# A change to a kernel

A Trainium2 kernel in raw Bass. Each change is traced through the code before it is run; then its result is given, and at the end why.

## The inputs

From the reference program:

~~~python
kernel_name = 'mk_adaln_ffn_d1_seqx_r4_1817b6'
~~~

The reference program's inputs, by name, type and shape:

~~~text
x: float32 [8, 256, 1024]
itok_B_0_7: int32 [8]
L0_cond_W: float32 [1024, 1024]
L0_cond_Wr: float32 [8, 1024]
L0_cond_A: float32 [8, 16, 1024]
L0_cond_B: float32 [8, 1024, 16]
L0_ffn_weight: float32 [1024, 1024]
L0_ffn_bias: float32 [1024]
L0_ffn_centroids: float32 [64, 1024]
L0_ffn_assignments: int32 [1024]
~~~

## The kernel

This version passes the check below. Parts that the changes do not touch are left out, as marked.

~~~python
from contextlib import ExitStack
import concourse.bass as bass
from concourse import mybir
ALU = mybir.AluOpType
ACT = mybir.ActivationFunctionType
AX_X = mybir.AxisListType.X
F32 = mybir.dt.float32
F32R = mybir.dt.float32r
BF16 = mybir.dt.bfloat16
I32 = mybir.dt.int32
U32 = mybir.dt.uint32
P = 128
HALF = 512
LANG_BIAS = 5.0
SCALING = 2.0
THRESHOLD = 0.01
TEMPERATURE = 0.1
NB, S, D, O, FO = 8, 256, 1024, 1024, 1024
E, R, C = 8, 16, 64
ER = E * R
NT = NB * S // P
NPAIR = NT // 2
KD = D // P
KO = O // P
KG = KD + 1
KH = KD // 2
AW = ER + E
AWG = AW + C
A1 = (HALF - C) // 2
A2 = (HALF - A1) // 2
PIECES = 4
JP = KO // PIECES
NQ = 4
STEPS = [(0, 1), (1, 2), (2, 3), (3, 4), (4, 6), (6, 8)]
R11, R21, R22, T1, T2, T3, T4 = range(7)
S1, S2, S3, S4 = range(4)
ROUTER_STEPS = 11
SOFT_STEPS = 7
WARM_UP = 19
BANK_G = [3, 2]
BANK_AW = [0, 4]
BANK_HGT = 6
BANK_X, BANK_Y, BANK_V, BANK_W = range(4)
def adaln_ffn_kernel(nc, x, xt, ids, w9, wq, awt, v1, v2, bias, assign, out):
    x_t = x.rearrange("b s d -> (b s) d")
    out_t = out.rearrange("b s d -> (b s) d")
    with ExitStack() as ctx:
        def sb(name, shape, dt, stack=ctx):
            return stack.enter_context(nc.sbuf_tensor(name, shape, dt))
        def sb_split(name, shape, stack=ctx):
            with nc.sbuf_tensor(name + "_raw", shape, F32) as raw:
                pass
            return raw, sb(name + "_lo", shape, F32R, stack)
        def sem(name):
            return ctx.enter_context(nc.semaphore(name))
        ident = sb("ident", [P, P], F32)
        gb_hi = sb("gb_hi", [P, C], F32R)
        gb_lo = sb("gb_lo", [P, C], F32R)
        onehot_a = sb("onehot_a", [C, FO], BF16)
        iota8 = sb("iota8", [P, E], F32)
        pidx = sb("pidx", [P, 1], F32)
        lang_bias = sb("lang_bias", [P, NB, E], F32)
        ones_b = sb("ones_b", [P, P], BF16)
        hit_sum = sb("hit_sum", [P, 2, C], F32)
        hit_b = sb("hit_b", [P, 2, C], BF16)
        csel = sb("csel", [C, P], BF16)
        qsel = sb("qsel", [P, NT], F32)
        rl = sb("rl", [P, 2, E], F32)
        m8 = sb("m8", [P, 2, 8], F32)
        idx8 = sb("idx8", [P, 2, 8], U32)
        diff = sb("diff", [P, 2], F32)
        e2 = sb("e2", [P, 2], F32)
        den = sb("den", [P, 2], F32)
        wts = sb("wts", [P, 2, 2], F32)
        pick = sb("pick", [P, 2, 2, E], F32)
        gates = sb("gates", [P, 2, E], F32)
        hg = sb("hg", [P, 2, ER], F32)
        mx = sb("mx", [P, 2], F32)
        negb = sb("negb", [P, 2], F32)
        ex = sb("ex", [P, 2, C], F32)
        esum = sb("esum", [P, 2], F32)
        rsum = sb("rsum", [P, 2], F32)
        hits = sb("hits", [P, 2, C], F32)
        ids_raw = sb("ids_raw", [P, NB], I32)
        hgt_hi = sb("hgt_hi", [P, 2 * P], F32R)
        hgt_lo = sb("hgt_lo", [P, 2 * P], F32R)
        with ExitStack() as early:
            as_raw = sb("as_raw", [C, FO], I32, early)
            as_neg = sb("as_neg", [C, FO], F32, early)
        hgt_all = sb("hgt_all", [P, NT * P], F32)
        gop_raw, gop_lo = sb_split("gop", [P, 7, KH, HALF])
        gop_hi_r = sb("gop_hi_r", [P, 3, KH, HALF], F32R)
        with ExitStack() as first_sweep:
            vt1_raw, vt1_lo = sb_split("vt1", [P, KO, HALF], first_sweep)
            vt1_hi = sb("vt1_hi", [P, KO, HALF], F32R, first_sweep)
        gop_hi_t = sb("gop_hi_t", [P, 4, KH, HALF], F32R)
        gb3_raw, gb3_lo = sb_split("gb3", [P, 3, HALF])
        with ExitStack() as early:
            awt_raw = sb("awt_raw", [P, KD, AW], F32, early)
        gb3_hi = sb("gb3_hi", [P, 3, HALF], F32R)
        with ExitStack() as first_blocks:
            wq_raw, wq_lo = sb_split("wq", [P, KO, NQ * P], first_blocks)
            pad0 = sb("pad0", [P, KO * (4 * A2 - NQ * P)], F32, first_blocks)
            wq_hi = sb("wq_hi", [P, KO, NQ * P], F32R, first_blocks)
        with ExitStack() as sweeps:
            vt2_raw, vt2_lo = sb_split("vt2", [P, KO, 4 * A2], sweeps)
            vt2_hi = sb("vt2_hi", [P, KO, 4 * A2], F32R, sweeps)
            aw_hi = sb("aw_hi", [P, KD, AWG], F32R, sweeps)
            aw_lo = sb("aw_lo", [P, KD, AWG], F32R, sweeps)
            w_hi, w_lo, w_in_place = [], [], []
            for b in range(2):
                w_hi.append(sb(f"w{b}_hi", [P, KO, P], F32R, sweeps))
                raw, lo = sb_split(f"w{b}", [P, KO, P], sweeps)
                w_in_place.append(raw)
                w_lo.append(lo)
            xt_raw, xt_lo, wraw = [], [], []
            for b in range(2):
                raw, lo = sb_split(f"xt{b}", [P, KD, P], sweeps)
                xt_raw.append(raw)
                xt_lo.append(lo)
            with ExitStack() as early:
                wraw = [sb(f"wraw{b}", [P, KO, P], F32, early) for b in range(2)]
            xt_hi = [sb(f"xt{b}_hi", [P, KD, P], F32R, sweeps) for b in range(2)]
        sl_s_hi = sb("sl_s_hi", [P, 4, KH, P], F32R)
        sl_s_lo = sb("sl_s_lo", [P, 4, KH, P], F32R)
        u = sb("u", [P, 4, HALF], F32)
        nat = [[sb(f"nat{s}{c}", [P, D], F32) for c in range(2)] if s == 0 else
               [sb(f"nat{s}0", [P, D], F32)] for s in range(2)]
        bias_row = sb("bias_row", [P, FO], F32)
        mask_row = sb("mask_row", [P, FO], BF16)
        hgm_hi = [sb(f"hgm{b}_hi", [P, 2 * P], F32R) for b in range(2)]
        hgm_lo = [sb(f"hgm{b}_lo", [P, 2 * P], F32R) for b in range(2)]
        pad1 = sb("pad1", [P, 2 * KD * AWG - 1024 - 512 - 1024], F32)
        sl_a_hi = sb("sl_a_hi", [P, KD, P], F32R)
        sl_a_lo = sb("sl_a_lo", [P, KD, P], F32R)
        sl_22_hi = sb("sl_22_hi", [P, KH, P], F32R)
        sl_22_lo = sb("sl_22_lo", [P, KH, P], F32R)
        nat[1].append(sb("nat11", [P, D], F32))
        pad2 = sb("pad2", [P, 2, KD, P], F32)
        s_raw = sb("s_raw", [P, 4, KH, P], F32)
        ps = ctx.enter_context(nc.psum_tensor("ps", [P, 8, HALF], F32))
        def ps_aw(n):
            at = BANK_AW[n % 2]
            return ps[:, at:at + 2, :]
        ps_hgt = ps[:, BANK_HGT, 0:2 * P]
        wq_landed = [sem(f"wq_landed{p}") for p in range(len(STEPS))]
        wq_hi_done = sem("wq_hi_done")
        wq_split = sem("wq_split")
        v1_landed = [sem(f"v1_landed{p}") for p in range(len(STEPS))]
        v2_landed = [sem(f"v2_landed{p}") for p in range(PIECES)]
        v1_hi = sem("v1_hi")
        v1_split = sem("v1_split")
        v2_hi = sem("v2_hi")
        v2_split = sem("v2_split")
        awt_landed = sem("awt_landed")
        awt_hi = sem("awt_hi")
        awt_split = sem("awt_split")
        ids_landed = sem("ids_landed")
        assign_landed = sem("assign_landed")
        bias_landed = sem("bias_landed")
        w_landed = [sem(f"w_landed{b}") for b in range(2)]
        w_hi_done = sem("w_hi_done")
        w_split = sem("w_split")
        xt_landed = [sem(f"xt_landed{c}") for c in range(2)]
        xt_hi_done = [sem(f"xt_hi_done{c}") for c in range(2)]
        xt_split = [sem(f"xt_split{c}") for c in range(2)]
        nat_landed = [[sem(f"nat_landed{s}{c}") for c in range(2)] for s in range(2)]
        out_stored = [[sem(f"out_stored{s}{c}") for c in range(2)] for s in range(2)]
        const_ready = sem("const_ready")
        setup_step = sem("setup_step")
        g_ready = sem("g_ready")
        g_evicted = sem("g_evicted")
        cent_split = sem("cent_split")
        t_step = sem("t_step")
        t_made = sem("t_made")
        r_hi = sem("r_hi")
        t_hi = sem("t_hi")
        gop_split = sem("gop_split")
        gbd_made = sem("gbd_made")
        gb3_hi_done = sem("gb3_hi_done")
        gb3_split = sem("gb3_split")
        aw_ready = [sem(f"aw_ready{c}") for c in range(2)]
        router = sem("router")
        e2_ready = sem("e2_ready")
        gates_ready = sem("gates_ready")
        hg_ready = sem("hg_ready")
        hgt_ready = sem("hgt_ready")
        hgt_stored = sem("hgt_stored")
        hgt_hi_done = sem("hgt_hi_done")
        hgt_split = sem("hgt_split")
        logits_ready = sem("logits_ready")
        soft = sem("soft")
        exp_done = sem("exp_done")
        hit_ready = sem("hit_ready")
        count_ready = sem("count_ready")
        csel_ready = sem("csel_ready")
        mask_ready = sem("mask_ready")
        mask_done = sem("mask_done")
        bias_masked = sem("bias_masked")
        l1_used = sem("l1_used")
        l22_used = sem("l22_used")
        s_step = sem("s_step")
        s_made = sem("s_made")
        sa_hi = sem("sa_hi")
        sa_split = sem("sa_split")
        s22_hi = sem("s22_hi")
        s22_split = sem("s22_split")
        ss_hi = sem("ss_hi")
        ss_split = sem("ss_split")
        hgm_hi_done = sem("hgm_hi_done")
        hgm_split = sem("hgm_split")
        x_bank = sem("x_bank")
        y_bank = sem("y_bank")
        v_bank = sem("v_bank")
        w_bank = sem("w_bank")
        p1_kept = sem("p1_kept")
        u2_kept = sem("u2_kept")
        u3_kept = sem("u3_kept")
        p5_kept = sem("p5_kept")
        sum11 = sem("sum11")
        sum12 = sem("sum12")
        sum21 = sem("sum21")
        sum22 = sem("sum22")
        based = [sem(f"based{c}") for c in range(2)]
        masked = [sem(f"masked{c}") for c in range(2)]
        result = [sem(f"result{c}") for c in range(2)]
        block = ctx.enter_context(nc.Block())
        W9 = list(range(KG)) + list(range(1, KG)) + [0]
        def w_count(q):
            return q - NQ + 1
        def bank_of(m):
            return NQ + m if m < NQ else BANK_G[(m + 1) % 2]
        def blocks_before(q):
            return q + 1 if q < KG else KG + 2 * (q - KG) + 2
        def chunk_number(n, c):
            return KG + 2 * n + c + 1
        @block.sync
        def _(sp):
            def flat(tile):
                return tile.rearrange("p k t -> p (k t)")
            def load_w(q):
                b = q % 2
                if q <= KG:
                    if q >= NQ + 2:
                        sp.wait_ge(w_split, w_count(q - 2))
                    sp.dma_start(flat(wraw[b][:]), w9[W9[q]]).then_inc(w_landed[b], 16)
                else:
                    sp.wait_ge(g_ready, blocks_before(q - 2))
                    sp.dma_start(flat(w_in_place[b][:]), w9[W9[q]]).then_inc(w_landed[b], 16)
            def load_xt(c, tile):
                sp.dma_start(flat(xt_raw[c][:]), xt[tile]).then_inc(xt_landed[c], 16)
            def load_first(p):
                j0, j1 = STEPS[p]
                at = slice(j0 * HALF, j1 * HALF)
                sp.dma_start(flat(vt1_raw[:, j0:j1, :]), v1[:, at]).then_inc(v1_landed[p], 16)
                sp.dma_start(flat(wq_raw[:, j0:j1, :]), wq[:, at]).then_inc(wq_landed[p], 16)
            def load_v2(p):
                sp.dma_start(flat(vt2_raw[:, JP * p:JP * p + JP, :]), v2[p]).then_inc(v2_landed[p], 16)
            def load_nat(i, c):
                s = i % 2
                if i >= 2:
                    sp.wait_ge(out_stored[s][c], 16 * (i // 2))
                sp.dma_start(nat[s][c][:], x_t[(2 * i + c) * P:(2 * i + c + 1) * P, :]).then_inc(nat_landed[s][c], 16)
            def store(i, c):
                s = i % 2
                sp.wait_ge(result[c], i + 1)
                sp.dma_start(out_t[(2 * i + c) * P:(2 * i + c + 1) * P, :], nat[s][c][:]).then_inc(out_stored[s][c], 16)
            for p in range(len(STEPS)):
                load_first(p)
            load_w(4)
            load_w(5)
            sp.dma_start(flat(awt_raw[:]), awt).then_inc(awt_landed, 16)
            sp.dma_start(ids_raw[:], ids.partition_broadcast(P)).then_inc(ids_landed, 16)
            sp.dma_start(as_raw[:], assign.partition_broadcast(C)).then_inc(assign_landed, 16)
            load_w(6)
            load_w(7)
            sp.wait_ge(g_ready, NQ)
            for p in range(PIECES):
                load_v2(p)
            load_w(8)
            load_w(9)
            load_xt(0, 0)
            load_xt(1, 1)
            load_w(10)
            for n in range(1, NPAIR):
                sp.wait_ge(aw_ready[0], n)
                load_xt(0, 2 * n)
                load_w(n + KG + 1)
                sp.wait_ge(aw_ready[1], n)
                load_xt(1, 2 * n + 1)
            sp.wait_ge(aw_ready[0], NPAIR)
            load_xt(0, 0)
            sp.wait_ge(aw_ready[1], NPAIR)
            load_xt(1, 1)
            sp.dma_start(bias_row[:], bias.partition_broadcast(P)).then_inc(bias_landed, 16)
            sp.wait_ge(g_ready, blocks_before(2 * KG - 1))
            for i in range(2):
                for c in range(2):
                    load_nat(i, c)
            for i in range(NPAIR):
                if i + 1 < NPAIR:
                    sp.wait_ge(s_made, i + 1)
                    sp.wait_ge(sa_split, i + 1)
                    load_xt(0, 2 * i + 2)
                    sp.wait_ge(s22_split, i + 1)
                    load_xt(1, 2 * i + 3)
                if i >= 1:
                    store(i - 1, 0)
                    store(i - 1, 1)
                    if i + 1 < NPAIR:
                        load_nat(i + 1, 0)
                        load_nat(i + 1, 1)
            i = NPAIR - 1
            store(i, 1)
            sp.wait_ge(result[0], i + 1)
            at = slice(2 * i * P, (2 * i + 1) * P)
            sp.dma_start(out_t[at, 0:HALF], nat[i % 2][0][:, 0:HALF]).then_inc(out_stored[i % 2][0], 16)
            sp.wait_ge(result[0], i + 2)
            sp.dma_start(out_t[at, HALF:FO], nat[i % 2][0][:, HALF:FO]).then_inc(out_stored[i % 2][0], 16)
            for s in range(2):
                for c in range(2):
                    sp.wait_ge(out_stored[s][c], 16 * (NPAIR // 2 + (s == i % 2 and c == 0)))
        @block.gpsimd
        def _(pool):
            nc.gpsimd.memset(ident[:], 0.0).then_inc(const_ready, 1)
            pool.wait_ge(const_ready, 1)
            nc.gpsimd.affine_select(out=ident[:], in_=ident[:], compare_op=ALU.not_equal, fill=1.0, base=0,
                                    pattern=[[-1, P]], channel_multiplier=1).then_inc(const_ready, 1)
            nc.gpsimd.iota(iota8[:], [[1, E]], base=0, channel_multiplier=0,
                           allow_small_or_imprecise_dtypes=True).then_inc(const_ready, 1)
            nc.gpsimd.iota(pidx[:], [[0, 1]], base=0, channel_multiplier=1,
                           allow_small_or_imprecise_dtypes=True).then_inc(const_ready, 1)
            nc.gpsimd.memset(ones_b[:], 1.0).then_inc(const_ready, 1)
        def raw_of(kb, cols):
            at = slice(R11, T3 + 1, T3) if kb % 2 == 0 else slice(R21, R22 + 1)
            return gop_raw[:, at, kb // 2, cols]
        def chunk_cols(c):
            return slice(A1 + c * A2, A1 + (c + 1) * A2)
        @block.scalar
        def _(act):
            def copy(dst, src):
                return nc.scalar.activation(dst, src, ACT.Copy)
            def split_w(q):
                b = q % 2
                if q >= NQ + 2:
                    act.wait_ge(g_ready, blocks_before(q - 2))
                act.wait_ge(w_landed[b], 16 * ((q - NQ) // 2 + 1))
                copy(w_hi[b][:], (wraw if q <= KG else w_in_place)[b][:]).then_inc(w_hi_done, 1)
            def split_first(p):
                j = slice(*STEPS[p])
                act.wait_ge(v1_landed[p], 16)
                copy(vt1_hi[:, j, :], vt1_raw[:, j, :]).then_inc(v1_hi, 1)
                act.wait_ge(wq_landed[p], 16)
                copy(wq_hi[:, j, :], wq_raw[:, j, :]).then_inc(wq_hi_done, 1)
            def split_v2(p):
                act.wait_ge(v2_landed[p], 16)
                j = slice(JP * p, JP * p + JP)
                copy(vt2_hi[:, j, :], vt2_raw[:, j, :]).then_inc(v2_hi, 1)
            def r_part(jj, cols, number):
                act.wait_ge(g_evicted, number)
                copy(gop_hi_r[:, :, jj, cols], gop_raw[:, 0:3, jj, cols]).then_inc(r_hi, 1)
            def t_part(jj):
                act.wait_ge(t_made, KH + jj + 1)
                copy(gop_hi_t[:, :, jj, :], gop_raw[:, T1:T4 + 1, jj, :]).then_inc(t_hi, 1)
            for p in range(len(STEPS)):
                split_first(p)
            split_w(4)
            split_w(5)
            def split_x(c, n):
                act.wait_ge(xt_landed[c], 16 * (n + 1))
                if n == 0:
                    act.wait_ge(w_split, w_count(KD + c))
                else:
                    act.wait_ge(aw_ready[c], n)
                copy(xt_hi[c][:], xt_raw[c][:]).then_inc(xt_hi_done[c], 1)
            for m in range(KG):
                if m == KD:
                    split_x(0, 0)
                    split_x(1, 0)
                elif m >= NQ:
                    split_w(m + 2)
                act.wait_ge(g_ready, m + 1)
                src = ps[:, bank_of(m), :]
                halves = src[:, 0:2 * A1].rearrange("p (h f) -> p h f", h=2)
                copy(gb3_raw[:, 0:2, 0:A1] if m == 0 else raw_of(m - 1, slice(0, A1)), halves)
                copy(gb_hi[:] if m == 0 else aw_hi[:, m - 1, AW:AWG], src[:, 2 * A1:HALF]).then_inc(g_evicted, 1)
                if NQ <= m < NQ + PIECES:
                    split_v2(m - NQ)
                if m == 3:
                    act.wait_ge(awt_landed, 16)
                    copy(aw_hi[:, :, 0:AW], awt_raw[:]).then_inc(awt_hi, 1)
                if m == KD:
                    split_w(m + 2)
                if m >= 2 and m % 2 == 0:
                    r_part(m // 2 - 1, slice(0, A1), m + 1)
            def evict(n, c):
                act.wait_ge(g_ready, chunk_number(n, c))
                halves = ps[:, BANK_G[c], 0:2 * A2].rearrange("p (h f) -> p h f", h=2)
                copy(raw_of(n, chunk_cols(c)) if n < KD else gb3_raw[:, 0:2, chunk_cols(c)],
                     halves).then_inc(g_evicted, 1)
            def router_exp(n):
                act.wait_ge(router, ROUTER_STEPS * n + 4)
                nc.scalar.activation(e2[:], diff[:], ACT.Exp).then_inc(e2_ready, 1)
            def keep_hgt(n):
                act.wait_ge(hgt_ready, n + 1)
                if n == 0:
                    act.wait_ge(setup_step, 7)
                copy(hgt_all[:, 2 * n * P:(2 * n + 2) * P], ps_hgt).then_inc(hgt_stored, 1)
                if n >= 1:
                    act.wait_ge(logits_ready, n)
                copy(hgt_hi[:], ps_hgt).then_inc(hgt_hi_done, 1)
            def softmax_exp(n):
                act.wait_ge(soft, SOFT_STEPS * n + 2)
                if n >= 1:
                    act.wait_ge(soft, SOFT_STEPS * (n - 1) + 5)
                for c in range(2):
                    nc.scalar.activation(ex[:, c, :], ps_aw(n)[:, c, AW:AWG], ACT.Exp, bias=negb[:, c:c + 1],
                                         scale=1.0 / TEMPERATURE, accum_out=esum[:, c:c + 1]).then_inc(exp_done, 1)
            for n in range(NPAIR):
                if n >= 1:
                    split_x(0, n)
                    if n >= 2 and n % 2 == 0:
                        r_part(n // 2 - 1, slice(A1, HALF), chunk_number(n - 1, 1))
                    elif n >= 2:
                        t_part(n // 2 - 1)
# ... lines 426 to 434 left out
            def keep(dst, bank, i, free, kept):
                if i >= 1:
                    act.wait_ge(free, i)
                copy(u[:, dst, :], ps[:, 4 * (i % 2) + bank, :]).then_inc(kept, 1)
            def hi_a(i):
                act.wait_ge(xt_landed[0], 16 * (NPAIR + i + 1))
                if i == 0:
                    act.wait_ge(g_ready, blocks_before(2 * KG - 2))
                else:
                    act.wait_ge(l1_used, i)
                copy(sl_a_hi[:], xt_raw[0][:]).then_inc(sa_hi, 1)
            def hi_22(i):
                act.wait_ge(xt_landed[1], 16 * (NPAIR + i + 1))
                if i == 0:
                    act.wait_ge(g_ready, blocks_before(2 * KG - 1))
                else:
                    act.wait_ge(l22_used, i)
                copy(sl_22_hi[:], xt_raw[1][:, 1::2, :]).then_inc(s22_hi, 1)
            def hi_s(i):
                act.wait_ge(s_made, i + 1)
                if i == 0:
                    act.wait_ge(g_ready, blocks_before(2 * KG - 1))
                else:
                    act.wait_ge(w_bank, 2 * i)
                copy(sl_s_hi[:], s_raw[:]).then_inc(ss_hi, 1)
            def hi_hgm(i):
                if i == 0:
                    act.wait_ge(aw_ready[1], NPAIR)
                if i >= 2:
                    act.wait_ge(w_bank, 2 * (i - 1))
                copy(hgm_hi[i % 2][:], hgt_all[:, 2 * i * P:(2 * i + 2) * P]).then_inc(hgm_hi_done, 1)
            hi_a(0)
            r_part(KH - 1, slice(A1, HALF), chunk_number(KD - 1, 1))
            t_part(KH - 1)
            router_exp(NPAIR - 1)
            evict(KD, 0)
            hi_hgm(0)
            evict(KD, 1)
            keep_hgt(NPAIR - 1)
            hi_22(0)
            for i in range(NPAIR):
                hi_s(i)
                act.wait_ge(x_bank, 3 * i + 1)
                keep(0, BANK_X, i, result[0], p1_kept)
                if i == 0:
                    act.wait_ge(gbd_made, 1)
                    copy(gb3_hi[:], gb3_raw[:]).then_inc(gb3_hi_done, 1)
                    hi_a(1)
                    softmax_exp(NPAIR - 1)
                elif i + 1 < NPAIR:
                    hi_a(i + 1)
                    hi_22(i + 1)
                    hi_hgm(i + 1)
                act.wait_ge(x_bank, 3 * i + 2)
                keep(1, BANK_X, i, result[0], u2_kept)
                act.wait_ge(w_bank, 2 * i + 1)
                keep(3, BANK_W, i, result[1], p5_kept)
                if i == 0:
                    hi_22(1)
                    hi_hgm(1)
                act.wait_ge(x_bank, 3 * i + 3)
                keep(2, BANK_X, i, result[1], u3_kept)
                if i == 0:
                    act.wait_ge(mask_ready, 1)
                    copy(mask_row[:].rearrange("p (c f) -> p c f", c=2), ps[:, 6:8, :]).then_inc(mask_done, 1)
        @block.vector
        def _(dve):
            def rest(dst, src, hi):
                return nc.vector.tensor_tensor(dst, src, hi.bitcast(F32), ALU.subtract)
            def minus(dst, a, b):
                return nc.vector.tensor_tensor(dst, a, b, ALU.subtract)
            def split_w(q):
                b = q % 2
                dve.wait_ge(w_hi_done, w_count(q))
                rest(w_lo[b][:], (wraw if q <= KG else w_in_place)[b][:], w_hi[b][:]).then_inc(w_split, 1)
            def split_first(p):
                j = slice(*STEPS[p])
                dve.wait_ge(v1_hi, p + 1)
                rest(vt1_lo[:, j, :], vt1_raw[:, j, :], vt1_hi[:, j, :]).then_inc(v1_split, 1)
                dve.wait_ge(wq_hi_done, p + 1)
                rest(wq_lo[:, j, :], wq_raw[:, j, :], wq_hi[:, j, :]).then_inc(wq_split, 1)
            def split_v2(p):
                dve.wait_ge(v2_hi, p + 1)
                j = slice(JP * p, JP * p + JP)
                rest(vt2_lo[:, j, :], vt2_raw[:, j, :], vt2_hi[:, j, :]).then_inc(v2_split, 1)
            def t_sums(k, jj, cols, number):
                g = gop_raw[:, :, jj, cols]
                dve.wait_ge(g_evicted, number)
                minus(g[:, T1, :], g[:, T3, :], g[:, R11, :]).then_inc(t_step, 1)
                dve.wait_ge(t_step, 3 * k + 1)
                minus(g[:, T3, :], g[:, R22, :], g[:, T3, :]).then_inc(t_step, 1)
                minus(g[:, T2, :], g[:, R22, :], g[:, T1, :]).then_inc(t_step, 1)
                dve.wait_ge(t_step, 3 * k + 3)
                minus(g[:, T4, :], g[:, T2, :], g[:, R21, :]).then_inc(t_made, 1)
            def r_rest(k, jj, cols):
                dve.wait_ge(t_made, k + 1)
                dve.wait_ge(r_hi, k + 1)
                rest(gop_lo[:, 0:3, jj, cols], gop_raw[:, 0:3, jj, cols], gop_hi_r[:, :, jj, cols]).then_inc(gop_split, 1)
            def t_rest(jj):
                dve.wait_ge(t_hi, jj + 1)
                rest(gop_lo[:, T1:T4 + 1, jj, :], gop_raw[:, T1:T4 + 1, jj, :], gop_hi_t[:, :, jj, :]).then_inc(gop_split, 1)
            for p in range(len(STEPS)):
                split_first(p)
            split_w(4)
            split_w(5)
            def split_x(c, n):
                dve.wait_ge(xt_hi_done[c], n + 1)
                rest(xt_lo[c][:], xt_raw[c][:], xt_hi[c][:]).then_inc(xt_split[c], 1)
            def set_up():
                dve.wait_ge(const_ready, 5)
                dve.wait_ge(ids_landed, 16)
                dve.wait_ge(assign_landed, 16)
                nc.vector.memset(hit_sum[:], 0.0).then_inc(setup_step, 1)
                nc.vector.tensor_tensor(lang_bias[:], ids_raw[:].unsqueeze(2).broadcast_to([P, NB, E]),
                                        iota8[:].unsqueeze(1).broadcast_to([P, NB, E]),
                                        ALU.is_equal).then_inc(setup_step, 1)
                nc.vector.tensor_scalar(as_neg[:], as_raw[:], 0.0, float(C), ALU.is_lt, ALU.mult).then_inc(setup_step, 1)
                dve.wait_ge(setup_step, 3)
                nc.vector.tensor_scalar(lang_bias[:], lang_bias[:], LANG_BIAS, None, ALU.mult).then_inc(setup_step, 1)
                nc.vector.tensor_tensor(as_neg[:], as_raw[:], as_neg[:], ALU.add).then_inc(setup_step, 1)
                dve.wait_ge(setup_step, 5)
                nc.vector.tensor_scalar(as_neg[:], as_neg[:], 0.0, float(C - 1), ALU.max, ALU.min).then_inc(setup_step, 1)
                dve.wait_ge(setup_step, 6)
                nc.vector.tensor_scalar(onehot_a[:], as_neg[:], pidx[0:C, :], None, ALU.is_equal).then_inc(setup_step, 1)
            for m in range(KG):
                if m == KD:
                    split_x(0, 0)
                    split_x(1, 0)
                elif m >= NQ:
                    split_w(m + 2)
                dve.wait_ge(g_evicted, m + 1)
                cent = ps[:, bank_of(m), 2 * A1:HALF]
                if m == 0:
                    rest(gb_lo[:], cent, gb_hi[:]).then_inc(cent_split, 1)
                else:
                    rest(aw_lo[:, m - 1, AW:AWG], cent, aw_hi[:, m - 1, AW:AWG]).then_inc(cent_split, 1)
                if NQ <= m < NQ + PIECES:
                    split_v2(m - NQ)
# ... lines 573 to 618 left out
            def split_hgt(n):
                dve.wait_ge(hgt_hi_done, n + 1)
                rest(hgt_lo[:], hgt_all[:, 2 * n * P:(2 * n + 2) * P], hgt_hi[:]).then_inc(hgt_split, 1)
            def softmax_max(n):
                base = SOFT_STEPS * n
                dve.wait_ge(logits_ready, n + 1)
                nc.vector.tensor_reduce(mx[:], ps_aw(n)[:, :, AW:AWG], AX_X, ALU.max).then_inc(soft, 1)
                dve.wait_ge(soft, base + 1)
                nc.vector.tensor_scalar(negb[:], mx[:], -1.0 / TEMPERATURE, None, ALU.mult).then_inc(soft, 1)
            def softmax_hits(n):
                base = SOFT_STEPS * n
                dve.wait_ge(exp_done, 2 * n + 2)
                nc.vector.reciprocal(rsum[:], esum[:]).then_inc(soft, 1)
                dve.wait_ge(soft, base + 3)
                for c in range(2):
                    nc.vector.tensor_scalar(hits[:, c, :], ex[:, c, :], rsum[:, c:c + 1], THRESHOLD,
                                            ALU.mult, ALU.is_gt).then_inc(soft, 1)
                dve.wait_ge(soft, base + 5)
                nc.vector.tensor_reduce(qsel[:, 2 * n:2 * n + 2], hits[:], AX_X, ALU.max).then_inc(soft, 1)
                nc.vector.tensor_tensor(hit_sum[:], hit_sum[:], hits[:], ALU.add).then_inc(soft, 1)
            for n in range(1, NPAIR):
# ... lines 640 to 642 left out
                if n >= 2 and n % 2 == 0:
                    t_sums(KH + jj, jj, slice(A1, HALF), chunk_number(n - 1, 1))
                    r_rest(KH + jj, jj, slice(A1, HALF))
                elif n >= 2:
                    t_rest(jj)
# ... lines 648 to 652 left out
            def s_sums(i):
                for c in range(2):
                    dve.wait_ge(xt_landed[c], 16 * (NPAIR + i + 1))
                if i >= 1:
                    dve.wait_ge(ss_split, i)
                else:
                    for c in range(2):
                        dve.wait_ge(aw_ready[c], NPAIR)
# ... lines 661 to 668 left out
            def rest_a(i):
                dve.wait_ge(sa_hi, i + 1)
                rest(sl_a_lo[:], xt_raw[0][:], sl_a_hi[:]).then_inc(sa_split, 1)
            def rest_22(i):
                dve.wait_ge(s22_hi, i + 1)
                rest(sl_22_lo[:], xt_raw[1][:, 1::2, :], sl_22_hi[:]).then_inc(s22_split, 1)
            def rest_s(i):
                dve.wait_ge(ss_hi, i + 1)
                rest(sl_s_lo[:], s_raw[:], sl_s_hi[:]).then_inc(ss_split, 1)
            def rest_hgm(i):
                dve.wait_ge(hgm_hi_done, i + 1)
                rest(hgm_lo[i % 2][:], hgt_all[:, 2 * i * P:(2 * i + 2) * P], hgm_hi[i % 2][:]).then_inc(hgm_split, 1)
            t_sums(2 * KH - 1, KH - 1, slice(A1, HALF), chunk_number(KD - 1, 1))
            r_rest(2 * KH - 1, KH - 1, slice(A1, HALF))
            rest_a(0)
            route(NPAIR - 1)
# ... lines 685 to 694 left out
            def bank(i, b):
                return ps[:, 4 * (i % 2) + b, :]
            def add11(i):
                dve.wait_ge(y_bank, i + 1)
                dve.wait_ge(p1_kept, i + 1)
                nc.vector.tensor_tensor(u[:, 0, :], bank(i, BANK_Y), u[:, 0, :], ALU.add).then_inc(sum11, 1)
            def add12(i):
                dve.wait_ge(w_bank, 2 * i + 2)
                dve.wait_ge(u2_kept, i + 1)
                nc.vector.tensor_tensor(u[:, 1, :], bank(i, BANK_W), u[:, 1, :], ALU.add).then_inc(sum12, 1)
            def add22(i):
                dve.wait_ge(p5_kept, i + 1)
                dve.wait_ge(u3_kept, i + 1)
                nc.vector.tensor_tensor(u[:, 3, :], bank(i, BANK_X), u[:, 3, :], ALU.add).then_inc(sum22, 1)
            def add21(i):
                dve.wait_ge(v_bank, i + 1)
                dve.wait_ge(u3_kept, i + 1)
                minus(u[:, 2, :], u[:, 2, :], bank(i, BANK_V)).then_inc(sum21, 1)
            def base(i, c, cols=slice(0, FO)):
                at = nat[i % 2][c][:, cols]
                dve.wait_ge(nat_landed[i % 2][c], 16 * (i // 2 + 1))
                nc.vector.scalar_tensor_tensor(out=at, in0=bias_row[:, cols], scalar=qsel[:, 2 * i + c:2 * i + c + 1],
                                               in1=at, op0=ALU.mult, op1=ALU.add).then_inc(based[c], 1)
            def mask(i, c):
                w = u[:, 2 * c:2 * c + 2, :].rearrange("p h f -> p (h f)")
                first, second = (sum11, sum12) if c == 0 else (sum21, sum22)
                dve.wait_ge(first, i + 1)
                dve.wait_ge(second, i + 1)
                nc.vector.scalar_tensor_tensor(out=w, in0=w, scalar=qsel[:, 2 * i + c:2 * i + c + 1], in1=mask_row[:],
                                               op0=ALU.mult, op1=ALU.mult).then_inc(masked[c], 1)
            def finish(i, c):
                w = u[:, 2 * c:2 * c + 2, :].rearrange("p h f -> p (h f)")
                at = nat[i % 2][c][:]
                dve.wait_ge(masked[c], i + 1)
                dve.wait_ge(based[c], i + 1)
                nc.vector.tensor_tensor(at, w, at, ALU.add).then_inc(result[c], 1)
            softmax_max(NPAIR - 1)
            s_sums(1)
# ... lines 733 to 748 left out
            for i in range(1, NPAIR):
                if i == 1:
                    base(0, 0)
                    mask(0, 0)
                    finish(0, 0)
                    rest_s(1)
                    base(0, 1)
                    mask(0, 1)
                    finish(0, 1)
                else:
                    add22(i - 1)
                    add21(i - 1)
                    base(i - 1, 1)
                    mask(i - 1, 1)
                    add12(i - 1)
                    base(i - 1, 0)
                    mask(i - 1, 0)
                    finish(i - 1, 1)
                    finish(i - 1, 0)
                    rest_s(i)
                if i + 1 < NPAIR:
                    s_sums(i + 1)
                add11(i)
                if i + 1 < NPAIR:
                    rest_a(i + 1)
                    rest_22(i + 1)
                    rest_hgm(i + 1)
            i = NPAIR - 1
            f1, f2 = slice(0, HALF), slice(HALF, FO)
            at = nat[i % 2][0]
            def mask_last(h, cols, done):
                dve.wait_ge(done, i + 1)
                nc.vector.scalar_tensor_tensor(out=u[:, h, :], in0=u[:, h, :], scalar=qsel[:, 2 * i:2 * i + 1],
                                               in1=mask_row[:, cols], op0=ALU.mult, op1=ALU.mult).then_inc(masked[0], 1)
            def finish_last(h, cols):
                dve.wait_ge(masked[0], i + 1 + h)
                dve.wait_ge(based[0], i + 1)
                nc.vector.tensor_tensor(at[:, cols], u[:, h, :], at[:, cols], ALU.add).then_inc(result[0], 1)
            base(i, 0)
            mask_last(0, f1, sum11)
            base(i, 1)
            finish_last(0, f1)
            add22(i)
            add21(i)
            mask(i, 1)
            finish(i, 1)
            add12(i)
            mask_last(1, f2, sum12)
            finish_last(1, f2)
        @block.tensor
        def _(pe):
            def three(dst, l_hi, l_lo, r_hi, r_lo, start, stop):
                nc.tensor.matmul(dst, l_hi, r_hi, start=start, stop=False, skip_group_check=True)
                nc.tensor.matmul(dst, l_hi, r_lo, start=False, stop=False, skip_group_check=True)
                return nc.tensor.matmul(dst, l_lo, r_hi, start=False, stop=stop, skip_group_check=True)
            pe.wait_ge(const_ready, 2)
            for _ in range(WARM_UP):
                nc.tensor.transpose(ps[:, 0, 0:P], ident[:], ident[:])
            def first(m, left, j, right, start=False, stop=False):
                return nc.tensor.matmul(ps[:, bank_of(m), :], left[:, j, m * P:(m + 1) * P], right[:, j, :],
                                        start=start, stop=stop, skip_group_check=True)
            pe.wait_ge(v1_hi, 1)
            pe.wait_ge(wq_hi_done, 1)
            for m in range(NQ):
                first(m, wq_hi, 0, vt1_hi, start=True)
            pe.wait_ge(v1_split, 1)
            for m in range(NQ):
                first(m, wq_hi, 0, vt1_lo)
            pe.wait_ge(wq_split, 1)
            for m in range(NQ):
                first(m, wq_lo, 0, vt1_hi)
            for p in range(1, len(STEPS)):
                pe.wait_ge(v1_split, p + 1)
                pe.wait_ge(wq_split, p + 1)
                for m in range(NQ):
                    for j in range(*STEPS[p]):
                        first(m, wq_hi, j, vt1_hi)
                        first(m, wq_hi, j, vt1_lo)
                        last = first(m, wq_lo, j, vt1_hi, stop=j == KO - 1)
                    if p == len(STEPS) - 1:
                        last.then_inc(g_ready, 1)
            for m in range(NQ, KG):
                b = m % 2
                if m >= NQ + 2:
                    pe.wait_ge(cent_split, m - 1)
                pe.wait_ge(w_split, w_count(m))
                for j in range(KO):
                    last = three(ps[:, bank_of(m), :], w_hi[b][:, j, :], w_lo[b][:, j, :], vt1_hi[:, j, :], vt1_lo[:, j, :],
                                 j == 0, j == KO - 1)
                last.then_inc(g_ready, 1)
            def chunk(n, c):
                q = KG + n
                b = q % 2
                if c == 0:
                    pe.wait_ge(w_split, w_count(q))
                if n == 0:
                    pe.wait_ge(cent_split, KD + c)
                    pe.wait_ge(v2_split, PIECES)
                else:
                    pe.wait_ge(g_evicted, chunk_number(n - 1, c))
                cols = slice(2 * A2 * c, 2 * A2 * (c + 1))
                for j in range(KO):
                    last = three(ps[:, BANK_G[c], 0:2 * A2], w_hi[b][:, j, :], w_lo[b][:, j, :], vt2_hi[:, j, cols],
                                 vt2_lo[:, j, cols], j == 0, j == KO - 1)
                last.then_inc(g_ready, 1)
            def token_product(c, n):
                pe.wait_ge(xt_split[c], n + 1)
                if n == 0:
                    pe.wait_ge(awt_split, 1)
                    pe.wait_ge(cent_split, KG)
                if n >= 2:
                    pe.wait_ge(exp_done, 2 * n - 2)
                for k in range(KD):
                    last = three(ps_aw(n)[:, c, 0:AWG], xt_hi[c][:, k, :], xt_lo[c][:, k, :], aw_hi[:, k, :],
                                 aw_lo[:, k, :], k == 0, k == KD - 1)
                last.then_inc(aw_ready[c], 1)
            def turn_hg(n):
                pe.wait_ge(hg_ready, n + 1)
                if n >= 1:
                    pe.wait_ge(hgt_hi_done, n)
                for c in range(2):
                    last = nc.tensor.transpose(ps_hgt[:, c * P:(c + 1) * P], hg[:, c, :], ident[:])
                last.then_inc(hgt_ready, 1)
            def lora_logits(n):
                pe.wait_ge(hgt_split, n + 1)
                for c in range(2):
                    t = slice(c * P, (c + 1) * P)
                    last = three(ps_aw(n)[:, c, AW:AWG], hgt_hi[:, t], hgt_lo[:, t], gb_hi[:], gb_lo[:], False, True)
                last.then_inc(logits_ready, 1)
# ... lines 878 to 889 left out
            def right(op):
                return (gop_hi_r, op) if op <= R22 else (gop_hi_t, op - T1)
            def product(i, bank, left, op, start, stop=True):
                hi, at = right(op)
                dst = ps[:, 4 * (i % 2) + bank, :]
                for k in range(KH):
                    l_hi, l_lo = left(k)
                    last = three(dst, l_hi, l_lo, hi[:, at, k, :], gop_lo[:, op, k, :], start and k == 0,
                                 stop and k == KH - 1)
                return last
            def lora(i, bank, c, half):
                t = slice(c * P, (c + 1) * P)
                return three(ps[:, 4 * (i % 2) + bank, :], hgm_hi[i % 2][:, t], hgm_lo[i % 2][:, t],
                             gb3_hi[:, half, :], gb3_lo[:, half, :], False, True)
            def l11(k):
                return sl_a_hi[:, 2 * k, :], sl_a_lo[:, 2 * k, :]
            def l12(k):
                return sl_a_hi[:, 2 * k + 1, :], sl_a_lo[:, 2 * k + 1, :]
            def l22(k):
                return sl_22_hi[:, k, :], sl_22_lo[:, k, :]
            def s_of(s):
                return lambda k: (sl_s_hi[:, s, k, :], sl_s_lo[:, s, k, :])
            def hit_counts():
                pe.wait_ge(hit_ready, 1)
                for c in range(2):
                    last = nc.tensor.matmul(ps[0:C, 7, 0:P], hit_b[:, c, :], ones_b[:], start=(c == 0), stop=(c == 1))
                last.then_inc(count_ready, 1)
            def column_mask():
                pe.wait_ge(csel_ready, 1)
                for c in range(2):
                    last = nc.tensor.matmul(ps[:, 6 + c, :], csel[:], onehot_a[:, c * HALF:(c + 1) * HALF],
                                            start=True, stop=True)
                last.then_inc(mask_ready, 1)
            def lora11(i):
                pe.wait_ge(hgm_split, i + 1)
                lora(i, BANK_Y, 0, 0).then_inc(y_bank, 1)
            def lora21(i):
                lora(i, BANK_V, 1, 2).then_inc(v_bank, 1)
# ... lines 928 to 973 left out
_INS = ["x", "xt", "itok_B_0_7", "w9", "wq", "awt", "v1", "v2", "L0_ffn_bias", "L0_ffn_assignments"]
def laid_out(x, A, Wr, W, B, V, cent):
# ... lines 976 to 980 left out
    def turned(v):
        v = v.reshape(v.shape[0], PIECES, JP, P).transpose(1, 3, 2, 0)
        return v.reshape(PIECES, P, -1)
    def both(lo, hi):
        return [V[lo:hi], V[HALF + lo:HALF + hi]]
    v1 = turned(np.concatenate(both(0, A1) + [cent], 0)).transpose(1, 0, 2).reshape(P, KO * HALF)
    v2 = turned(np.concatenate(both(A1, A1 + A2) + both(A1 + A2, HALF), 0))
    w9 = np.concatenate([b, w], 0)
    wq = w9[0:NQ].reshape(NQ, P, KO, P).transpose(1, 2, 0, 3).reshape(P, KO * NQ * P)
    return {"xt": xt, "w9": w9, "wq": wq, "awt": awt, "v1": v1, "v2": v2}
def kernel(**inputs):
    import numpy as np
# ... lines 993 to 999 left out
    for name in _INS:
        a = np.ascontiguousarray(given[name])
        arrays[f"in_{name}"] = a
        args.append(nc.dram_tensor(f"in_{name}", a.shape, mybir.dt.from_np(a.dtype), kind="ExternalInput").ap())
    shape = given["x"].shape
    out = nc.dram_tensor("out_0", shape, F32, kind="ExternalOutput").ap()
# ... lines 1006 to 1009 left out
~~~

## The check

Each version is built for the chip and then run in the instruction-level simulator with its race detector on. The run must end, and the outputs must be finite and agree with the reference within bounds. A version can fail by a data race, a semaphore race, a deadlock, NaN or inf, wrong values, a read of memory that it has not written, or a refusal by the build. The simulator fills memory that was never written with NaN and refuses most reads of bytes that still belong to an earlier tile.

## Change 1, to the kernel above

~~~diff
--- before.py
+++ after.py
@@ -31,12 +31,13 @@
 PIECES = 4
 JP = KO // PIECES
 NQ = 4
+ACT_LOADS = 2
 STEPS = [(0, 1), (1, 2), (2, 3), (3, 4), (4, 6), (6, 8)]
 R11, R21, R22, T1, T2, T3, T4 = range(7)
 S1, S2, S3, S4 = range(4)
 ROUTER_STEPS = 11
 SOFT_STEPS = 7
-WARM_UP = 19
+WARM_UP = 15
 BANK_G = [3, 2]
 BANK_AW = [0, 4]
 BANK_HGT = 6
@@ -144,6 +145,7 @@
             return ps[:, at:at + 2, :]
         ps_hgt = ps[:, BANK_HGT, 0:2 * P]
         wq_landed = [sem(f"wq_landed{p}") for p in range(len(STEPS))]
+        wq0_hi = sem("wq0_hi")
         wq_hi_done = sem("wq_hi_done")
         wq_split = sem("wq_split")
         v1_landed = [sem(f"v1_landed{p}") for p in range(len(STEPS))]
@@ -253,7 +255,8 @@
                 j0, j1 = STEPS[p]
                 at = slice(j0 * HALF, j1 * HALF)
                 sp.dma_start(flat(vt1_raw[:, j0:j1, :]), v1[:, at]).then_inc(v1_landed[p], 16)
-                sp.dma_start(flat(wq_raw[:, j0:j1, :]), wq[:, at]).then_inc(wq_landed[p], 16)
+                if p >= ACT_LOADS:
+                    sp.dma_start(flat(wq_raw[:, j0:j1, :]), wq[:, at]).then_inc(wq_landed[p], 16)
             def load_v2(p):
                 sp.dma_start(flat(vt2_raw[:, JP * p:JP * p + JP, :]), v2[p]).then_inc(v2_landed[p], 16)
             def load_nat(i, c):
@@ -350,8 +353,9 @@
                 j = slice(*STEPS[p])
                 act.wait_ge(v1_landed[p], 16)
                 copy(vt1_hi[:, j, :], vt1_raw[:, j, :]).then_inc(v1_hi, 1)
-                act.wait_ge(wq_landed[p], 16)
-                copy(wq_hi[:, j, :], wq_raw[:, j, :]).then_inc(wq_hi_done, 1)
+                if p >= 1:
+                    act.wait_ge(wq_landed[p], 16)
+                    copy(wq_hi[:, j, :], wq_raw[:, j, :]).then_inc(wq_hi_done, 1)
             def split_v2(p):
                 act.wait_ge(v2_landed[p], 16)
                 j = slice(JP * p, JP * p + JP)
@@ -362,6 +366,10 @@
             def t_part(jj):
                 act.wait_ge(t_made, KH + jj + 1)
                 copy(gop_hi_t[:, :, jj, :], gop_raw[:, T1:T4 + 1, jj, :]).then_inc(t_hi, 1)
+            for p in range(ACT_LOADS):
+                j0, j1 = STEPS[p]
+                nc.scalar.dma_start(wq_raw[:, j0:j1, :].rearrange("p j t -> p (j t)"),
+                                    wq[:, j0 * HALF:j1 * HALF]).then_inc(wq_landed[p], 16)
             for p in range(len(STEPS)):
                 split_first(p)
             split_w(4)
@@ -509,9 +517,15 @@
                 rest(w_lo[b][:], (wraw if q <= KG else w_in_place)[b][:], w_hi[b][:]).then_inc(w_split, 1)
             def split_first(p):
                 j = slice(*STEPS[p])
+                if p == 0:
+                    dve.wait_ge(wq_landed[0], 16)
+                    nc.vector.tensor_copy(wq_hi[:, j, :], wq_raw[:, j, :]).then_inc(wq0_hi, 1)
                 dve.wait_ge(v1_hi, p + 1)
                 rest(vt1_lo[:, j, :], vt1_raw[:, j, :], vt1_hi[:, j, :]).then_inc(v1_split, 1)
-                dve.wait_ge(wq_hi_done, p + 1)
+                if p == 0:
+                    dve.wait_ge(wq0_hi, 1)
+                else:
+                    dve.wait_ge(wq_hi_done, p)
                 rest(wq_lo[:, j, :], wq_raw[:, j, :], wq_hi[:, j, :]).then_inc(wq_split, 1)
             def split_v2(p):
                 dve.wait_ge(v2_hi, p + 1)
@@ -808,7 +822,7 @@
                 return nc.tensor.matmul(ps[:, bank_of(m), :], left[:, j, m * P:(m + 1) * P], right[:, j, :],
                                         start=start, stop=stop, skip_group_check=True)
             pe.wait_ge(v1_hi, 1)
-            pe.wait_ge(wq_hi_done, 1)
+            pe.wait_ge(wq0_hi, 1)
             for m in range(NQ):
                 first(m, wq_hi, 0, vt1_hi, start=True)
             pe.wait_ge(v1_split, 1)
~~~

### Trace

1. The diff, hunk by hunk.
 - Constants: `ACT_LOADS = 2` is new; `WARM_UP` goes from 19 to 15 (transposes into PSUM bank 0).
 - Semaphore: `wq0_hi` is new.
 - Sync `load_first`: the `wq_raw` load is issued only for p >= 2.
 - Scalar `split_first`: the `wq_hi` copy and its wait on `wq_landed[p]` happen only for p >= 1, so `wq_hi_done` gets five increments instead of six.
 - Scalar prologue: two DMAs fill `wq_raw` columns j = 0 and j = 1 and increment `wq_landed[0]` and `wq_landed[1]`.
 - Vector `split_first`: for p = 0 it copies `wq_raw` to `wq_hi` and increments `wq0_hi`; the later waits become `wq0_hi >= 1`, or `wq_hi_done >= p`.
 - Tensor: the wait on `wq_hi_done` becomes `wq0_hi >= 1`.

2. Is every `wq_raw` step loaded exactly once? `STEPS` has six entries. ACT issues p = 0 (columns 0:512) and p = 1 (512:1024). Sync issues p = 2 (1024:1536), p = 3 (1536:2048), p = 4 (2048:3072) and p = 5 (3072:4096). The destination for p = 0 is `wq_raw[:, 0:1, :]`, [128, 1, 512], flattened to [128, 512], against source `wq[:, 0:512]`, also 512 wide. `wq` is the kernel's DRAM argument, and `wq_raw` is the same tensor that sync fills. All eight j are covered, with no overlap between the two queues.

3. Is the new DMA legal on its engine? It is a plain F32 to F32 copy into SBUF, with no cast or transpose. The Trainium skill's DMA page says that plain DMAs from SP or ACT are hardware-generated, so the issuer suits the transfer. The scalar block has its own `rearrange` and does not use sync's local `flat`. The operand is fine.

4. Can two DMAs in flight confuse a semaphore? ACT's two loads increment different semaphores, `wq_landed[0]` and `wq_landed[1]`, each by 16. Each of the six semaphores has one DMA in the printed code. The DMA page warns that only the full 16 means that all data landed, and that completion is not FIFO per issuing engine. Vector waits `dve.wait_ge(wq_landed[0], 16)`, and ACT waits 16 on `wq_landed[1]` and on each later one. No consumer leans on queue order between the loads.

5. Who writes `wq_hi` before each read? For p = 0 it is now Vector:
 `nc.vector.tensor_copy(wq_hi[:, j, :], wq_raw[:, j, :]).then_inc(wq0_hi, 1)`
 with j = 0:1, after `wq_landed[0]` reaches 16. For p = 1 ACT makes the first `wq_hi_done` increment, and for p = 5 the fifth. No step is left unwritten and none is written twice.

6. Do the shifted counts match? Vector at p = 1 waits `wq_hi_done >= 1`, which is ACT's copy of step 1. At p = 3 it waits for 3, the copy of step 3; at p = 5 it waits for 5, the copy of step 5 and the last. ACT's copies are issued in p order on one strict FIFO engine, and each increment is attached to its copy. The old wait was p + 1 over six increments; the new one is p over five, so the shift is consistent. `v1_hi` still gets six increments, and its wait of p + 1 is unchanged. The printed code has no other wait on `wq_hi_done` than Vector's; the tensor wait on it was the one replaced. An off-by-one was the suspicion here, and the numbers refute it.

7. Is the same-engine read after write on Vector ordered? `wq_lo` and `wq_raw` share bytes, because `sb_split` closes the raw tensor before allocating the lo one. The copy reads `wq_raw` and writes `wq_hi`. Later `rest(wq_lo[:, j, :], wq_raw[:, j, :], wq_hi[:, j, :])` reads `wq_hi` and overwrites `wq_raw`. The Vector page warns that the pipeline drain does not make such a read safe without a semaphore. Between the two stands `dve.wait_ge(wq0_hi, 1)`, on the copy's own completion increment. That one wait covers both the read of `wq_hi` and the overwrite of `wq_raw`. The in-between `rest` on `vt1_lo` touches other bytes.

8. Is the result of the copy right in value? The destination is F32R, as it was for ACT's copy, and Vector already writes F32R outputs through `rest`. A conversion on write gives hi, and the rest is raw minus hi as stored. The skill pages do not spell out Vector's float32r rounding. Source and destination differ only in dtype, and hi plus lo reconstructs raw whatever the exact rounding, so a coarse difference is not expected. Both operands are SBUF and start on the same partition.

9. Does the tensor engine start too early? It waits `v1_hi >= 1` and `wq0_hi >= 1`, then issues `first(m, wq_hi, 0, vt1_hi, start=True)` for m = 0..3 in banks 4..7. Both operands exist at j = 0. `vt1_lo` follows `v1_split >= 1`, and `wq_lo` follows `wq_split >= 1`. For p = 1 it waits `wq_split >= 2`, which is Vector's rest of step 1, itself after `wq_hi_done >= 1`. For p = 5 it waits for 6, which implies `wq_hi_done >= 5`. Every ACT write of `wq_hi` therefore precedes its matmul.

10. Does the removed ACT wait leave later reuse of these bytes uncovered? `vt2_raw` and `vt2_hi` reuse the space of `wq_raw` and `wq_hi`. Sync loads v2 after `sp.wait_ge(g_ready, NQ)`. Those four increments come at p = 5, after `wq_split >= 6`, so all Vector work on wq is complete, the new copy included. Both ACT DMAs had to land before: Vector waited on the first, and ACT waited on the second before a copy that Vector awaited. ACT's `split_v2` writes `vt2_hi` only after `v2_landed[p]`, which descends from the same `g_ready`. The move to another queue opens no gap, and nothing printed uses these bytes before the first loads.

11. Could the new waits form a cycle? ACT issues its two DMAs with no wait, then waits for `v1_landed[0]` from sync, whose first loads wait on nothing. Vector waits on `wq_landed[0]`, which needs only ACT's first instruction, then on `v1_hi`. Tensor waits on both. ACT never waits on Vector in these six steps. The chain runs one way.

12. Warm-up: fifteen transposes write bank 0, columns 0:128, from `ident` after `const_ready >= 2`. They carry no semaphore, and the first real groups use banks 4..7 with `start=True`. No later count depends on their number. One semaphore was added, and no SBUF tensor.

13. Weighing: no fault was found. The riskiest new access is Vector's in-place `rest` at p = 0 straight after its own copy, closed by `dve.wait_ge(wq0_hi, 1)`; next is the shifted `wq_hi_done`, closed by `dve.wait_ge(wq_hi_done, p)` against ACT's five copies. The left-out lines could in principle hold another user of these semaphores, but nothing printed suggests one. The forecast is that the version passes.

Verdict before the run: it passes the check (chance of passing: 94 in 100).

### Result

The version passed the check. It also gave the right result on a Trainium2 chip.

## Why change 1 passed

A near version failed with a semaphore race:

~~~text
SemaphoreRace: Activation (I-252) increments semaphore 106:wq_hi_done from 1 to 2 and is not ordered after DVE (I-723)'s wait for it >= 1, which can be met by DVE (I-719) (incremented it to 1) and also by this update: on hardware the wait may pass after either.
~~~

From that version to this one:

~~~diff
--- before.py
+++ after.py
@@ -38,5 +38,5 @@
 ROUTER_STEPS = 11
 SOFT_STEPS = 7
-WARM_UP = 19
+WARM_UP = 15
 BANK_G = [3, 2]
 BANK_AW = [0, 4]
@@ -146,4 +146,5 @@
         ps_hgt = ps[:, BANK_HGT, 0:2 * P]
         wq_landed = [sem(f"wq_landed{p}") for p in range(len(STEPS))]
+        wq0_hi = sem("wq0_hi")
         wq_hi_done = sem("wq_hi_done")
         wq_split = sem("wq_split")
@@ -519,8 +520,11 @@
                 if p == 0:
                     dve.wait_ge(wq_landed[0], 16)
-                    nc.vector.tensor_copy(wq_hi[:, j, :], wq_raw[:, j, :]).then_inc(wq_hi_done, 1)
+                    nc.vector.tensor_copy(wq_hi[:, j, :], wq_raw[:, j, :]).then_inc(wq0_hi, 1)
                 dve.wait_ge(v1_hi, p + 1)
                 rest(vt1_lo[:, j, :], vt1_raw[:, j, :], vt1_hi[:, j, :]).then_inc(v1_split, 1)
-                dve.wait_ge(wq_hi_done, p + 1)
+                if p == 0:
+                    dve.wait_ge(wq0_hi, 1)
+                else:
+                    dve.wait_ge(wq_hi_done, p)
                 rest(wq_lo[:, j, :], wq_raw[:, j, :], wq_hi[:, j, :]).then_inc(wq_split, 1)
             def split_v2(p):
@@ -819,5 +823,5 @@
                                         start=start, stop=stop, skip_group_check=True)
             pe.wait_ge(v1_hi, 1)
-            pe.wait_ge(wq_hi_done, 1)
+            pe.wait_ge(wq0_hi, 1)
             for m in range(NQ):
                 first(m, wq_hi, 0, vt1_hi, start=True)
~~~

The easiest place to break was the split of `wq_hi`'s writers. Vector now writes j = 0, while ACT writes the later steps, and ACT waits only for `v1_landed[p]` and `wq_landed[p]`, never for Vector's copy. So on a counter that both engines raise, a wait that ACT's increments alone can meet, such as one for the first count, does not tell a reader that j = 0 is ready. `.then_inc(wq0_hi, 1)` gives Vector's copy its own semaphore with that single increment. Vector and tensor wait on it for step 0, and `wq_hi_done` keeps ACT's five in-order increments, matched by `dve.wait_ge(wq_hi_done, p)`.

The near version put Vector's increment on `wq_hi_done`. The message names Activation (I-252) raising it from 1 to 2, unordered after DVE (I-723)'s wait for >= 1, which DVE (I-719) can also meet. I-719 is likely the `tensor_copy`, I-252 ACT's copy at p = 1, and I-723 the wait before the first `wq_lo` subtraction. Met by ACT alone, that wait would not prove `wq_hi[:, 0:1, :]` written (not run). The tensor engine's `wq_hi_done >= 1` was open to the same. The rule behind the message: an increment that could meet a wait in place of one that it counted must be ordered after the wait or after the increments that it counted.

The trace in hindsight. The forecast was right. Steps 5 and 6 decided it: they give each part of `wq_hi` one writer and count five ACT increments against waits of 1 to 5. Step 7 adds `wq0_hi` between copy and subtraction. The trace did not spell out that ACT could run ahead of Vector on one shared counter, though its counts exclude that here. Step 8's float32r rounding rested on a guess; the right result in the simulator and on the chip settles that for these inputs. Step 13's doubt about left-out users of the semaphores is settled for the checker by the clean run.

To carry over. When part of a producer's work moves to another engine, check whether both engines raise one semaphore without an order between them; if so, a wait for its first count does not say whose part is done.
